# A change to a kernel

A Trainium2 kernel in Tile for eight cores. Each change is traced through the code before it is run; then its result is given, and at the end why.

## The reference

~~~python
import numpy as np
import jax
import jax.numpy as jnp
def _softmax(x, axis=-1):
    return jax.nn.softmax(x, axis=axis)
def _gelu(x):
    return jax.nn.gelu(x, approximate=True)
def _silu(x):
    return jax.nn.silu(x)
def _sigmoid(x):
    return jax.nn.sigmoid(x)
def _layernorm(x, axis=-1, eps=1e-05):
    m = jnp.mean(x, axis=axis, keepdims=True)
    v = jnp.var(x, axis=axis, keepdims=True)
    return (x - m) / jnp.sqrt(v + eps)
def _scatter_add(tgt, idx, src, axis=0):
    return tgt.at[idx].add(src)
def _segment_sum(src, seg, n):
    return jax.ops.segment_sum(src, seg, n)
kernel_name = 'mk_macaron_d1_jaxref_r4_257eb4'
def setup_float32(seed: int=0):
    np.random.seed(seed)
    _w = jnp.asarray
    def _L0_attn_setup():
        import jax, jax.numpy as jnp
        import numpy as np
        MASK_VAL = -1000000000.0
        D_MODEL = 256
        N_HEADS = 16
        key = jax.random.key(0)
        ks = jax.random.split(key, 7)
        b, n, d = (2, 512, D_MODEL)
        def xavier(k, shape):
            fan_in, fan_out = (shape[1], shape[0])
            lim = float(np.sqrt(6.0 / (fan_in + fan_out)))
            return jax.random.uniform(k, shape, jnp.float32, -lim, lim)
        return {'x': jax.random.normal(ks[0], (b, n, d), jnp.float32), 'Wq': xavier(ks[1], (d, d)), 'bq': jnp.zeros((d,), jnp.float32), 'Wkv': xavier(ks[2], (2 * d, d)), 'bkv': jnp.zeros((2 * d,), jnp.float32), 'Wo': xavier(ks[3], (d, d)), 'bo': jnp.zeros((d,), jnp.float32)}
    _L0_attn_in = _L0_attn_setup()
    def _L0_ffn_setup():
        import jax, jax.numpy as jnp
        import numpy as np
        CAPACITY_FACTOR = 1.25
        key = jax.random.key(0)
        ks = jax.random.split(key, 6)
        B, S, H, E = (4, 1024, 256, 8)
        scale = 1.0 / np.sqrt(H)
        return {'tokens': jax.random.normal(ks[0], (B, S, H), dtype=jnp.float32), 'gate_w': jax.random.normal(ks[1], (E, H), dtype=jnp.float32) * scale, 'w1': jax.random.normal(ks[2], (E, H, H), dtype=jnp.float32) * scale, 'b1': jax.random.normal(ks[3], (E, H), dtype=jnp.float32) * 0.01, 'w2': jax.random.normal(ks[4], (E, H, H), dtype=jnp.float32) * scale, 'b2': jax.random.normal(ks[5], (E, H), dtype=jnp.float32) * 0.01}
    _L0_ffn_in = _L0_ffn_setup()
    _d = {'L0_attn_x': _L0_attn_in['x'], 'L0_attn_Wq': _L0_attn_in['Wq'], 'L0_attn_bq': _L0_attn_in['bq'], 'L0_attn_Wkv': _L0_attn_in['Wkv'], 'L0_attn_bkv': _L0_attn_in['bkv'], 'L0_attn_Wo': _L0_attn_in['Wo'], 'L0_attn_bo': _L0_attn_in['bo'], 'L0_ffn_gate_w': _L0_ffn_in['gate_w'], 'L0_ffn_w1': _L0_ffn_in['w1'], 'L0_ffn_b1': _L0_ffn_in['b1'], 'L0_ffn_w2': _L0_ffn_in['w2'], 'L0_ffn_b2': _L0_ffn_in['b2']}
    _x0 = _d['L0_attn_x']
    _d['L0_attn_x'] = jax.random.normal(jax.random.fold_in(jax.random.key(0), 1), (8, 1024, 256), dtype=_x0.dtype)
    del _x0
    return _d
def reference_float32(L0_attn_x, L0_attn_Wq, L0_attn_bq, L0_attn_Wkv, L0_attn_bkv, L0_attn_Wo, L0_attn_bo, L0_ffn_gate_w, L0_ffn_w1, L0_ffn_b1, L0_ffn_w2, L0_ffn_b2):
    def _L0_attn_ref(x, Wq, bq, Wkv, bkv, Wo, bo):
        import jax, jax.numpy as jnp
        import numpy as np
        MASK_VAL = -1000000000.0
        D_MODEL = 256
        N_HEADS = 16
        b, n, d = x.shape
        h = N_HEADS
        hd = d // h
        scale = hd ** (-0.5)
        q = x @ Wq.T + bq
        kv = x @ Wkv.T + bkv
        k, v = jnp.split(kv, 2, axis=-1)
        def to_heads(t):
            return t.reshape(b, n, h, hd).transpose(0, 2, 1, 3)
        q, k, v = (to_heads(q), to_heads(k), to_heads(v))
        dots = jnp.einsum('bhid,bhjd->bhij', q * scale, k)
        causal = jnp.triu(jnp.ones((n, n), bool), k=1)
        dots = jnp.where(causal, MASK_VAL, dots)
        attn = jax.nn.softmax(dots, axis=-1)
        out = jnp.einsum('bhij,bhjd->bhid', attn, v)
        out = out.transpose(0, 2, 1, 3).reshape(b, n, d)
        return out @ Wo.T + bo
    def _L0_ffn_ref(tokens, gate_w, w1, b1, w2, b2):
        import jax, jax.numpy as jnp
        import numpy as np
        CAPACITY_FACTOR = 1.25
        B, S, H = tokens.shape
        E = gate_w.shape[0]
        N = B * S
        cap = int(CAPACITY_FACTOR * N / E)
        x = tokens.reshape(N, H)
        probs = jax.nn.softmax(x @ gate_w.T, axis=-1)
        top2_w, top2_idx = jax.lax.top_k(probs, 2)
        a_e = top2_idx.reshape(-1)
        a_w = top2_w.reshape(-1)
        tok_id = jnp.arange(2 * N) // 2
        counts = jnp.bincount(a_e, length=E)
        keep = counts <= cap
        valid = keep[a_e]
        onehot = jax.nn.one_hot(a_e, E, dtype=jnp.int32)
        pos = jnp.take_along_axis(jnp.cumsum(onehot, axis=0) - 1, a_e[:, None], axis=1)[:, 0]
        p = jnp.where(valid, jnp.minimum(pos, cap - 1), cap)
        x_a = x[tok_id]
        buf = jnp.zeros((E, cap + 1, H), dtype=x.dtype).at[a_e, p].set(x_a)
        h = jax.nn.silu(jnp.einsum('ech,efh->ecf', buf, w1) + b1[:, None, :])
        y = jnp.einsum('ecf,egf->ecg', h, w2) + b2[:, None, :]
        contrib = y[a_e, p] * (a_w * valid.astype(x.dtype))[:, None]
        out = contrib.reshape(N, 2, H).sum(axis=1)
        return out.reshape(B, S, H)
    x = L0_attn_x
    x = x + 0.5 * _L0_ffn_ref(_layernorm(x, axis=-1), L0_ffn_gate_w, L0_ffn_w1, L0_ffn_b1, L0_ffn_w2, L0_ffn_b2)
    x = x + _L0_attn_ref(_layernorm(x, axis=-1), L0_attn_Wq, L0_attn_bq, L0_attn_Wkv, L0_attn_bkv, L0_attn_Wo, L0_attn_bo)
    x = x + 0.5 * _L0_ffn_ref(_layernorm(x, axis=-1), L0_ffn_gate_w, L0_ffn_w1, L0_ffn_b1, L0_ffn_w2, L0_ffn_b2)
    return x
_drawn_inputs = setup_float32
def setup_float32(seed=0):
    import zlib
    import numpy as np
    out = dict(_drawn_inputs(seed))
    spreads = {'L0_attn_bq': (0.0, 0.8), 'L0_attn_bkv': (0.0, 0.1), 'L0_attn_bo': (0.0, 0.1)}
    factors = {}
    for name, (base, spread) in spreads.items():
        noise = np.random.default_rng([zlib.crc32(name.encode()), seed]).standard_normal(out[name].shape)
        drawn = base * np.exp(spread * noise) if base else spread * noise
        out[name] = jnp.asarray(drawn.astype(out[name].dtype))
    for name, factor in factors.items():
        out[name] = (out[name] * factor).astype(out[name].dtype)
    return out
def setup_inputs():
    return {k: jnp.asarray(v).astype(jnp.bfloat16) for k, v in setup_float32(0).items()}
def reference(**inputs):
    out = reference_float32(**{k: v.astype(jnp.float32) for k, v in inputs.items()})
    return jax.tree.map(lambda v: v.astype(jnp.bfloat16), out)
~~~

## The kernel

This version passes the check below.

~~~python
from concourse import mybir, bass
from concourse.masks import make_identity
BF = mybir.dt.bfloat16
F32 = mybir.dt.float32
I32 = mybir.dt.int32
AF = mybir.ActivationFunctionType
ALU = mybir.AluOpType
AX = mybir.AxisListType
RANKS = [list(range(8))]
EPS = 1e-5
CAP = 1280.0
def input_shard_spec():
    return {"L0_attn_x": (("core_a", "core_b", "hbm"), None, None)}
class K:
    pass
CHUNKS = [[0, 1], [2, 3], [4, 5], [6, 7]]
CH = {t: (c, i) for c, ts in enumerate(CHUNKS) for i, t in enumerate(ts)}
def load_all(k):
    nc, c = k.nc, k.const
    ins = k.ins
    k.xs = [c.tile([128, len(ts), 256], BF, name=f"xs{i}") for i, ts in enumerate(CHUNKS)]
    k.wq = c.tile([128, 2, 256], BF, name="wq")
    k.wk = c.tile([128, 2, 256], BF, name="wk")
    k.wv = c.tile([128, 2, 256], BF, name="wv")
    k.wo = c.tile([128, 2, 256], BF, name="wo")
    k.gate = c.tile([8, 256], BF, name="gate")
    k.brow = c.tile([1, 4, 256], BF, name="brow")
    warm = c.tile([1, 2], F32, name="warm")
    nc.vector.memset(warm[:], 0.0)
    k.wkv_in = ins["L0_attn_Wkv"][:, :].rearrange("(o p) i -> p o i", p=128)
    nc.scalar.dma_start(out=k.wq[:], in_=ins["L0_attn_Wq"][:, :].rearrange("(o p) i -> p o i", p=128))
    load_x(k, 0)
    nc.sync.dma_start(out=k.wk[:], in_=k.wkv_in[:, 0:2])
    nc.scalar.dma_start(out=k.brow[:, 0, :], in_=ins["L0_attn_bq"][None, :])
    nc.sync.dma_start(out=k.brow[:, 1:3, :], in_=ins["L0_attn_bkv"][None, :].rearrange("o (a d) -> o a d", a=2))
    nc.scalar.activation(warm[:], warm[:], AF.Exp)
    load_x(k, 1)
    nc.sync.dma_start(out=k.wv[:], in_=k.wkv_in[:, 2:4])
def load_x(k, c):
    a, b = 128 * CHUNKS[c][0], 128 * CHUNKS[c][-1] + 128
    k.nc.sync.dma_start(out=k.xs[c][:], in_=k.ins["L0_attn_x"][0, a:b, :].rearrange("(t p) d -> p t d", p=128))
def load_late(k, what):
    nc, ins = k.nc, k.ins
    if what in (2, 3):
        nc.vector.memset(k.xs[what][:, 0, 0:2], 0.0)
        load_x(k, what)
        return
    nc.vector.memset(k.gate[:, 0:2], 0.0)
    nc.vector.memset(k.wo[:, 0, 0:2], 0.0)
    nc.sync.dma_start(out=k.gate[:], in_=ins["L0_ffn_gate_w"][:, :])
    nc.sync.dma_start(out=k.wo[:], in_=ins["L0_attn_Wo"][:, :].rearrange("(o p) i -> p o i", p=128))
    nc.sync.dma_start(out=k.brow[:, 3, :], in_=ins["L0_attn_bo"][None, :])
def constants(k):
    nc, c = k.nc, k.const
    k.zer = c.tile([128, 512], BF, name="zer")
    nc.vector.memset(k.zer[:], 0.0)
    k.ident = c.tile([128, 128], BF, name="ident")
    make_identity(nc, k.ident[:])
    k.hsel = c.tile([128, 8], BF, name="hsel")
    nc.gpsimd.memset(k.hsel[:], 1.0)
    nc.gpsimd.affine_select(out=k.hsel[:], in_=k.hsel[:], compare_op=ALU.is_ge, fill=0.0, base=0, pattern=[[-16, 8]], channel_multiplier=1)
    nc.gpsimd.affine_select(out=k.hsel[:], in_=k.hsel[:], compare_op=ALU.is_ge, fill=0.0, base=15, pattern=[[16, 8]], channel_multiplier=-1)
    k.mhalf = c.tile([128, 2], F32, name="mhalf")
    nc.vector.memset(k.mhalf[:], -0.5)
    k.ones = c.tile([128, 256], BF, name="ones")
    nc.vector.memset(k.ones[:], 1.0)
    k.fail = c.tile([128, 4], BF, name="fail")
    nc.vector.memset(k.fail[:], 0.0)
    k.cm1 = c.tile([128, 8], F32, name="cm1")
    k.cm2 = c.tile([128, 8], F32, name="cm2")
    nc.vector.memset(k.cm1[:], 0.0)
    nc.vector.memset(k.cm2[:], 0.0)
    k.rstd = {}
    k.l1s = c.tile([128, 8, 8], F32, name="l1s")
    for n, w in (("wqT", 256), ("wkT", 256), ("wvT", 256), ("woT", 264), ("wgl", 8)):
        setattr(k, n, c.tile([128, 2, w], BF, name=n))
def masks(k):
    nc, c = k.nc, k.const
    k.mask = c.tile([128, 192], BF, name="mask")
    nc.gpsimd.memset(k.mask[:], 1.0)
    for (p0, c0) in ((0, 0), (64, 0), (64, 64), (0, 128)):
        nc.gpsimd.affine_select(out=k.mask[p0:p0 + 64, c0:c0 + 64], in_=k.mask[p0:p0 + 64, c0:c0 + 64],
                                compare_op=ALU.is_ge, fill=0.0, base=0, pattern=[[1, 64]], channel_multiplier=-1)
def v_consts(k):
    nc, c = k.nc, k.const
    for i, ts in enumerate(CHUNKS):
        v = named(k, [128, len(ts), 24, 17], f"v{i}")
        nc.gpsimd.memset(v[:, :, :, 16], 1.0)
        vz = named(k, [128, len(ts), 8, 2, 17], f"vz{i}")
        nc.gpsimd.memset(vz[64:128, :, :, 0, :], 0.0)
        nc.gpsimd.memset(vz[0:64, :, :, 1, :], 0.0)
def bias_cols(k):
    k.hsel2 = k.const.tile([128, 8], BF, name="hsel2")
    k.nc.gpsimd.tensor_scalar(out=k.hsel2[:], in0=k.hsel[:], scalar1=10.25, scalar2=None, op0=ALU.mult)
def block_mask(k):
    nc, c = k.nc, k.const
    k.bm = c.tile([128, 8, 128], BF, name="bm")
    nc.vector.tensor_copy(k.bm[:], k.hsel[:].unsqueeze(2).to_broadcast([128, 8, 128]))
def named(k, shape, name):
    if name not in k.names:
        k.names[name] = k.const.tile(shape, BF, name=name)
    return k.names[name]
def psA(k, shape=(128, 512), dtype=F32):
    return k.pA.tile(list(shape), dtype, name="A", tag="A")
def psC(k):
    return k.pC.tile([128, 512], F32, name="C", tag="C")
def psS(k, shape=(128, 2, 512), dtype=F32):
    return k.pS.tile(list(shape), dtype, name="S", tag="S")
def weights_T(k, src, dst, ps, eng="act"):
    nc = k.nc
    for db in range(2):
        for ob in range(2):
            nc.tensor.transpose(ps[:, db * 256 + ob * 128: db * 256 + ob * 128 + 128], src[:, ob, db * 128:db * 128 + 128], k.ident[:])
    (nc.scalar.copy if eng == "act" else nc.vector.tensor_copy)(dst[:].rearrange("p d o -> p (d o)"), ps[:, 0:512])
def weights_rest(k):
    nc, c = k.nc, k.const
    gf = c.tile([8, 256], F32, name="gf")
    gm = c.tile([8, 1], F32, name="gm")
    nc.vector.tensor_reduce(out=gm[:], in_=k.gate[:], op=ALU.add, axis=AX.X)
    nc.vector.tensor_scalar(out=gm[:], in0=gm[:], scalar1=1.0 / 256.0, scalar2=None, op0=ALU.mult)
    nc.vector.tensor_scalar(out=gf[:], in0=k.gate[:], scalar1=gm[:, 0:1], scalar2=None, op0=ALU.subtract)
    ghl = c.tile([8, 2, 256], BF, name="ghl")
    nc.vector.tensor_copy(ghl[:, 0, :], gf[:])
    nc.vector.tensor_sub(ghl[:, 1, :], gf[:], ghl[:, 0, :])
    pg = psA(k, (128, 1024), BF)
    for i in range(2):
        for db in range(2):
            nc.tensor.transpose(pg[:, (i * 2 + db) * 8:(i * 2 + db) * 8 + 8], ghl[:, i, db * 128:db * 128 + 128], k.ident[0:8, 0:8])
    k.gT = c.tile([128, 2, 2, 8], BF, name="gT")
    nc.vector.tensor_copy(k.gT[:].rearrange("p a b e -> p (a b e)"), pg[:, 0:32])
def weights_out(k):
    nc, c = k.nc, k.const
    ps = psA(k, (128, 1024), BF)
    for fb in range(2):
        for ob in range(2):
            nc.tensor.transpose(ps[:, fb * 256 + ob * 128: fb * 256 + ob * 128 + 128],
                                k.wo[:, ob, fb * 128:fb * 128 + 128], k.ident[:])
    nc.vector.tensor_copy(k.woT[:, :, 0:256], ps[:, 0:512].rearrange("p (f o) -> p f o", f=2))
def weights_out2(k):
    nc, c = k.nc, k.const
    pw = psA(k)
    for fb in range(2):
        n = 0
        for ob in range(2):
            for i in range(2):
                nc.tensor.matmul(pw[:, fb * 8:fb * 8 + 8], k.wo[:, ob, fb * 128:fb * 128 + 128], k.gT[:, i, ob, :],
                                 start=(n == 0), stop=(n == 3))
                n += 1
    for i in range(2):
        for b in range(2):
            nc.tensor.matmul(pw[:, 16 + i * 2 + b:17 + i * 2 + b], k.brow[:, 2 + i, b * 128:b * 128 + 128], k.ones[0:1, 0:1],
                             start=True, stop=True)
    wgf = c.tile([128, 2, 8], F32, name="wgf")
    bcol = k.bcol = c.tile([128, 4], BF, name="bcol")
    nc.vector.tensor_copy(wgf[:].rearrange("p a e -> p (a e)"), pw[:, 0:16])
    nc.vector.tensor_copy(bcol[:], pw[:, 16:20])
    nc.vector.tensor_copy(k.woT[:, :, 256:264], wgf[:])
    nc.vector.tensor_sub(k.wgl[:], wgf[:], k.woT[:, :, 256:264])
def weights_out3(k):
    nc, c = k.nc, k.const
    bcol = k.bcol
    pc = psA(k)
    nc.tensor.matmul(pc[0:1, 0:256], k.ones[0:1, 0:1], k.brow[:, 3, :], start=True, stop=False)
    nc.tensor.matmul(pc[0:1, 256:264], bcol[:, 2:3], k.gT[:, 0, 0, :], start=False, stop=False)
    nc.tensor.matmul(pc[0:1, 256:264], bcol[:, 3:4], k.gT[:, 0, 1, :], start=False, stop=False)
    nc.tensor.matmul(pc[0:1, 256:264], bcol[:, 2:3], k.gT[:, 1, 0, :], start=False, stop=False)
    nc.tensor.matmul(pc[0:1, 256:264], bcol[:, 3:4], k.gT[:, 1, 1, :], start=False, stop=False)
    for fb in range(2):
        nc.tensor.matmul(pc[0:1, 256:264], bcol[:, fb:fb + 1], k.wgl[:, fb, :], start=False, stop=False)
        nc.tensor.matmul(pc[0:1, 0:264], bcol[:, fb:fb + 1], k.woT[:, fb, :], start=False, stop=(fb == 1))
    cf = c.tile([1, 264], F32, name="cf")
    k.crow = c.tile([1, 2, 264], BF, name="crow")
    nc.vector.tensor_copy(cf[:], pc[0:1, 0:264])
    nc.vector.tensor_copy(k.crow[:, 0, :], cf[:])
    nc.vector.tensor_sub(k.crow[:, 1, :], cf[:], k.crow[:, 0, :])
def weights_out4(k):
    nc, c = k.nc, k.const
    pb = psA(k)
    nc.tensor.matmul(pb[:, 0:264], k.ones[0:1, 0:128], k.crow[:, 0, :], start=True, stop=False)
    nc.tensor.matmul(pb[:, 0:264], k.ones[0:1, 0:128], k.crow[:, 1, :], start=False, stop=True)
    k.cb = c.tile([128, 264], F32, name="cb")
    nc.vector.tensor_copy(k.cb[:], pb[:, 0:264])
def ln_stats(k, c):
    nc, w = k.nc, k.work
    n = len(CHUNKS[c])
    xs = k.xs[c]
    mv = k.const.tile([128, n, 2], F32, name=f"mv{c}")
    ve = k.const.tile([128, n], F32, name=f"ve{c}")
    st = w.tile([128, n, 6], F32, name="st")
    for t in range(n):
        nc.vector.bn_stats(out=st[:, t, :], in_=xs[:, t, :])
    for t in range(n):
        nc.vector.bn_aggr(out=mv[:, t, :], in_=st[:, t, :])
    nc.vector.tensor_scalar(out=ve[:], in0=mv[:, :, 1], scalar1=EPS, scalar2=None, op0=ALU.add)
    rstd = k.const.tile([128, n], F32, name=f"rstd{c}")
    k.rstd[c] = rstd
    nc.gpsimd.tensor_tensor(out=rstd[:], in0=ve[:], in1=k.mhalf[:, 0:n], op=ALU.pow)
    k.mv[c], k.ve[c] = mv, ve
def ln_apply(k, c, eng=None):
    n = len(CHUNKS[c])
    xs, mv = k.xs[c], k.mv[c]
    xn = k.const.tile([128, n, 256], BF, name=f"xn{c}")
    for t in range(n):
        (eng or k.nc.vector).tensor_scalar(out=xn[:, t, :], in0=xs[:, t, :], scalar1=mv[:, t, 0:1], scalar2=k.rstd[c][:, t:t + 1],
                                           op0=ALU.subtract, op1=ALU.mult)
    k.xn[c] = xn
def xn_transpose(k, c, px):
    nc = k.nc
    n = len(CHUNKS[c])
    xn = k.xn[c]
    for t in range(n):
        for db in range(2):
            nc.tensor.transpose(px[:, db * 128 * n + t * 128:db * 128 * n + t * 128 + 128], xn[:, t, db * 128:db * 128 + 128], k.ident[:])
    xT = k.const.tile([128, 2, 128 * n], BF, name=f"xT{c}")
    nc.vector.tensor_copy(xT[:], px[:, 0:256 * n].rearrange("p (d n) -> p d n", d=2))
    k.xT[c] = xT
def qk_mm(k, c, which, ps):
    nc = k.nc
    m = 128 * len(CHUNKS[c])
    wT = (k.wqT, k.wkT)[which]
    for g in range(2):
        o = ps[:, g * m:g * m + m]
        nc.tensor.matmul(o, k.brow[:, which, 128 * g:128 * g + 128], k.ones[0:1, 0:m], start=True, stop=False)
        for db in range(2):
            nc.tensor.matmul(o, wT[:, db, 128 * g:128 * g + 128], k.xT[c][:, db, :], start=False, stop=(db == 1))
def qk_evac(k, c, which, ps, act=False):
    m = 128 * len(CHUNKS[c])
    dst = named(k, [128, 2, m], f"{'qk'[which]}T{c}")
    (k.qT, k.kT)[which][c] = dst
    src = ps[:, 0:2 * m].rearrange("p (g n) -> p g n", g=2)
    (k.nc.scalar.copy if act else k.nc.vector.tensor_copy)(dst[:], src)
def qk_part(k, c, which, ps, act=False):
    qk_mm(k, c, which, ps)
    qk_evac(k, c, which, ps, act)
def qb_piece(k, t, g, eng):
    c, i = CH[t]
    qb = named(k, [128, 2, 8, 128], f"qB{t}")
    eng.tensor_tensor(out=qb[:, g], in0=k.qT[c][:, g, 128 * i:128 * i + 128].unsqueeze(1).to_broadcast([128, 8, 128]),
                      in1=k.bm[:], op=ALU.mult)
    k.qB[t] = qb
def make_qb(k, t, mask, engs):
    c, i = CH[t]
    qb = named(k, [128, 2, 8, 128], f"qB{t}")
    for g in range(2):
        engs[g].tensor_tensor(out=qb[:, g], in0=k.qT[c][:, g, 128 * i:128 * i + 128].unsqueeze(1).to_broadcast([128, 8, 128]),
                              in1=mask[:], op=ALU.mult)
    k.qB[t] = qb
def v_tile(k, c, t, eng):
    nc = k.nc
    n = len(CHUNKS[c])
    xT = k.xT[c]
    v = named(k, [128, n, 24, 17], f"v{c}")
    k.v[c] = v
    wodd = k.wvT[:].rearrange("p d (q s j) -> p d q s j", s=2, j=16)
    ps = psA(k)
    for db in range(2):
        nc.tensor.matmul(ps[:, 0:256], xT[:, db, t * 128:t * 128 + 128], k.wvT[:, db, :], start=(db == 0), stop=(db == 1))
    for half in range(2):
        src = t * 128 + 64 * (1 - half)
        for db in range(2):
            nc.tensor.matmul(ps[64 * half:64 * half + 64, 256:384], xT[:, db, src:src + 64], wodd[:, db, :, 1, :],
                             start=(db == 0), stop=(db == 1))
    src = ps[:, 0:384].rearrange("p (h j) -> p h j", j=16)
    if eng is nc.scalar:
        eng.copy(v[:, t, :, 0:16], src)
    else:
        eng.tensor_copy(v[:, t, :, 0:16], src)
    vz = named(k, [128, n, 8, 2, 17], f"vz{c}")
    k.vz[c] = vz
    nc.gpsimd.tensor_copy(vz[0:64, t, :, 0, :], v[0:64, t, 0:16:2, :])
    nc.gpsimd.tensor_copy(vz[64:128, t, :, 1, :], v[64:128, t, 16:24, :])
def gate1(k, c):
    nc, w = k.nc, k.work
    xT = k.xT[c]
    ps = psA(k)
    ts = CHUNKS[c]
    std = w.tile([128, 2], F32, name="std")
    nc.vector.tensor_mul(std[:, 0:len(ts)], k.ve[c][:], k.rstd[c][:])
    for t in range(len(ts)):
        m = 0
        for db in range(2):
            for i in range(2):
                nc.tensor.matmul(ps[:, 8 * t:8 * t + 8], xT[:, db, t * 128:t * 128 + 128], k.gT[:, i, db, :],
                                 start=(m == 0), stop=(m == 3))
                m += 1
    lg = w.tile([128, 2, 8], F32, name="lg")
    nc.vector.tensor_copy(lg[:, 0:len(ts)].rearrange("p t e -> p (t e)"), ps[:, 0:8 * len(ts)])
    for t in range(len(ts)):
        m8 = w.tile([128, 8], F32, name="m8")
        nc.vector.max(out=m8[:], in_=lg[:, t, :])
        nc.vector.scalar_tensor_tensor(out=k.cm1[:], in0=lg[:, t, :], scalar=m8[:, 1:2], in1=k.cm1[:], op0=ALU.is_ge, op1=ALU.add)
        nc.vector.tensor_scalar(out=k.l1s[:, ts[t], :], in0=lg[:, t, :], scalar1=std[:, t:t + 1], scalar2=None, op0=ALU.mult)
def keep_warm(k, ps, n):
    for _ in range(n):
        k.nc.tensor.matmul(ps, k.zer[:, 0:128], k.zer[:, 0:ps.shape[1]], start=True, stop=True)
def make_sets():
    sets = []
    for t in range(8):
        kinds = [("full", kt) for kt in range(t)]
        kinds.insert(max(t - 1, 0) if t > 1 else t, ("diag", t))
        if t == 7:
            sets += [(t, kind, g, kt) for g in range(2) for kind, kt in kinds]
        else:
            sets += [(t, kind, g, kt) for kind, kt in kinds for g in range(2)]
    return sets
def scores_mm(k, t, kind, g, kt):
    nc = k.nc
    S = psS(k)
    c, i = CH[kt]
    ks = k.kT[c][:, g, 128 * i:128 * i + 128]
    if kind == "full":
        for b in range(2):
            nc.tensor.matmul(S[:, b, :], ks, k.qB[t][:, g, 4 * b:4 * b + 4].rearrange("p h n -> p (h n)"), start=True, stop=True)
        return S
    for step in range(4):
        for b in range(2):
            qv = k.qB[t][:, g, 4 * b:4 * b + 4].rearrange("p (a s) n -> p a s n", s=2)
            Sv = S[:, b, 0:384].rearrange("p (a n) -> p a n", a=2)
            if step == 0:
                nc.tensor.matmul(Sv[0:64, :, 0:128], ks[:, 0:64], qv[:, :, 0, :], start=True, stop=True)
            elif step == 1:
                nc.tensor.matmul(Sv[64:128, :, 64:128], ks[:, 64:128], qv[:, :, 0, 64:128], start=True, stop=True)
            elif step == 2:
                nc.tensor.matmul(Sv[0:64, :, 128:192], ks[:, 64:128], qv[:, :, 1, 64:128], start=True, stop=True)
            else:
                o = Sv[64:128].rearrange("p a (b n) -> p a b n", b=3)[:, :, 0:3:2, :]
                nc.tensor.matmul(o, ks[:, 0:64], qv[:, :, 1, :].rearrange("p a (b n) -> p a b n", b=2), start=True, stop=True)
    return S
def scores_exp(k, t, kind, g, kt, S):
    nc = k.nc
    P = k.pp.tile([128, 2, 512], BF, name="P", tag="P")
    w = 512 if kind == "full" else 384
    nc.scalar.activation(P[:, :, 0:w], S[:, :, 0:w], AF.Exp, scale=k.scale.get(t, 0.25))
    return P
def diag_mask(k, P):
    pv = P[:, :, 0:384].rearrange("p b (c n) -> p b c n", c=2)
    k.nc.vector.tensor_tensor(out=pv, in0=pv, in1=k.mask[:].unsqueeze(1).unsqueeze(1).to_broadcast([128, 2, 2, 192]), op=ALU.mult)
def get_acc(k, t):
    if t not in k.acc:
        a = psC(k)
        k.acc[t] = a
        k.nc.tensor.matmul(a[:, 0:272], k.zer[:, 0:128], k.zer[:, 0:272], start=True, stop=False, skip_group_check=True)
    return k.acc[t]
def emit_pv(k, t, kind, g, kt, P):
    nc = k.nc
    acc = get_acc(k, t)
    c, i = CH[kt]
    v = k.v[c][:, i]
    def mm(out, lhsT, rhs):
        nc.tensor.matmul(out, lhsT, rhs, start=False, stop=False, skip_group_check=True)
    if kind == "full":
        for j in range(8):
            h = 8 * g + j
            mm(acc[:, 17 * h:17 * h + 17], P[:, j // 4, 128 * (j % 4):128 * (j % 4) + 128], v[:, h, :])
    else:
        for j in range(4):
            q = 4 * g + j
            o = 192 * (j % 2)
            b = j // 2
            mm(acc[0:64, 34 * q:34 * q + 34], P[:, b, o:o + 64], k.vz[c][:, i, q].rearrange("p s j -> p (s j)"))
            mm(acc[64:128, 34 * q:34 * q + 17], P[:, b, o + 64:o + 128], v[:, 2 * q, :])
            mm(acc[64:128, 34 * q + 17:34 * q + 34], P[:, b, o + 128:o + 192], v[:, 16 + q, :])
def finish_norm(k, t, acc=None, gs=(0, 1)):
    nc, w = k.nc, k.work
    if acc is None:
        acc = k.acc.pop(t) if 1 in gs else k.acc[t]
    a, b = 8 * gs[0], 8 * gs[-1] + 8
    av = acc[:, 0:272].rearrange("p (h j) -> p h j", h=16)
    rs = w.tile([128, 16], F32, name="rs")
    nc.vector.reciprocal(rs[:, a:b], av[:, a:b, 16])
    on = named(k, [128, 256], f"on{t}")
    nc.vector.tensor_tensor(out=on[:, 16 * a:16 * b].rearrange("p (h j) -> p h j", j=16), in0=av[:, a:b, 0:16],
                            in1=rs[:, a:b].unsqueeze(2).to_broadcast([128, b - a, 16]), op=ALU.mult)
    k.on[t] = on
def norm_mm(k, c, sq, ps):
    nc = k.nc
    m = 0
    for i in range(2):
        for which in range(2):
            for g in range(2):
                nc.tensor.matmul(ps[:, 8 * m:8 * m + 8], sq[:, which, g, 128 * i:128 * i + 128], (k.hsel, k.hsel2)[which][:],
                                 start=True, stop=True)
                m += 1
    junk = k.work.tile([128, 64], BF, name="junk")
    nc.vector.tensor_scalar(out=junk[:], in0=ps[:, 0:64], scalar1=1024.0, scalar2=None, op0=ALU.is_gt, op1=ALU.max,
                            accum_out=k.fail[:, c:c + 1])
def norm_scale(k, c, ps, one):
    nc = k.nc
    for i in range(c + 1):
        nc.tensor.matmul(ps[:, 64:65], k.ones[:, 0:128], k.fail[:, i:i + 1], start=(i == 0), stop=(i == c))
    s = k.const.tile([128, 1], F32, name=f"scale{c}")
    nc.vector.tensor_scalar(out=s[:], in0=ps[:, 64:65], scalar1=0.0, scalar2=one, op0=ALU.is_le, op1=ALU.mult)
    return s
def scale_q(k, c, ps):
    s = norm_scale(k, c, ps, 1.0)
    k.nc.vector.tensor_scalar(out=k.qT[c][:], in0=k.qT[c][:], scalar1=s[:, 0:1], scalar2=None, op0=ALU.mult)
def squares(k, c):
    sq = k.work.tile([128, 2, 2, 256], BF, name="sq")
    for which, src in enumerate((k.qT[c], k.kT[c])):
        k.nc.vector.tensor_tensor(out=sq[:, which], in0=src[:], in1=src[:], op=ALU.mult)
    return sq
def flag_exchange(k):
    nc, w, cc = k.nc, k.work, k.cc
    cat = w.tile([128, 16], BF, name="cat")
    anyf = w.tile([128, 1], F32, name="anyf")
    nc.vector.tensor_reduce(out=anyf[:], in_=k.fail[:], op=ALU.max, axis=AX.X)
    nc.vector.scalar_tensor_tensor(out=cat[:, 0:8], in0=anyf[:].to_broadcast([128, 8]), scalar=-32768.0, in1=k.cm1[:],
                                   op0=ALU.mult, op1=ALU.add)
    nc.vector.tensor_copy(cat[:, 8:16], k.cm2[:])
    ps = psA(k)
    nc.tensor.matmul(ps[:, 0:16], k.ones[:, 0:128], cat[:], start=True, stop=True)
    mine = w.tile([128, 16], F32, name="mine")
    nc.vector.tensor_copy(mine[:], ps[:, 0:16])
    inc = cc.remote_dma_broadcast_einops(k.call[:], mine[:], remote_sem=cc.sems[8], repeat="R p f -> S p R f")
    cc.wait_inc(cc.sems[8], inc, acquire=[k.call[:]])
def flag_value(k):
    nc, w = k.nc, k.work
    k.tot = k.const.tile([1, 16], F32, name="tot")
    k.le = k.const.tile([1, 2, 8], I32, name="le")
    k.fi = k.const.tile([1, 4], I32, name="fi")
    nc.vector.tensor_reduce(out=k.tot[:], in_=k.call[0:1].rearrange("p r e -> p e r"), op=ALU.add, axis=AX.X)
    nc.vector.tensor_scalar(out=k.le[:].rearrange("p a e -> p (a e)"), in0=k.tot[:], scalar1=CAP, scalar2=None, op0=ALU.is_le)
    nc.vector.tensor_reduce(out=k.fi[:, 0:1], in_=k.le[:].rearrange("p a e -> p (a e)"), op=ALU.max, axis=AX.X)
    nc.vector.tensor_reduce(out=k.fi[:, 1:2], in_=k.le[:, 0, :], op=ALU.max, axis=AX.X)
    return nc.values_load(k.fi[0:1, 0:1], min_val=0, max_val=1)
def slow_path(k):
    nc, tc, ins = k.nc, k.tc, k.ins
    with tc.sbuf_pool(name="sc", bufs=1) as sc, tc.sbuf_pool(name="sw", bufs=2) as sw:
        k.sc, k.sw = sc, sw
        k.identf = sc.tile([128, 128], F32, name="identf")
        nc.vector.tensor_copy(k.identf[:], k.ident[:])
        k.negm = sc.tile([128, 128], F32, name="negm")
        nc.gpsimd.memset(k.negm[:], 0.0)
        nc.gpsimd.affine_select(out=k.negm[:], in_=k.negm[:], compare_op=ALU.is_ge, fill=-4e9, base=0, pattern=[[-1, 128]],
                                channel_multiplier=1)
        slow_weights(k)
        x0 = sc.tile([128, 8, 256], F32, name="x0")
        for t in range(8):
            nc.vector.tensor_copy(x0[:, t, :], k.xo[t][:, 0:256])
        hard = nc.values_load(k.fi[0:1, 1:2], min_val=0, max_val=1)
        with tc.If(hard > 0):
            for t in range(8):
                c, i = CH[t]
                nc.vector.tensor_copy(x0[:, t, :], k.xs[c][:, i, :])
            slow_moe(k, x0, 0)
            slow_attention(k, x0)
        slow_moe(k, x0, 1)
        xf = sc.tile([128, 8 * 256], BF, name="xf")
        nc.vector.tensor_copy(xf[:], x0[:].rearrange("p t d -> p (t d)"))
        with tc.collective(replica_groups=RANKS, shared_outs=[b[:] for b in k.ball], sems=8) as cc:
            for t in range(8):
                ball = k.ball[t]
                inc = cc.remote_dma_broadcast_einops(ball[:], xf[:, 256 * t:256 * t + 256], remote_sem=cc.sems[t],
                                                     repeat="R p f -> S p R f")
                cc.wait_inc(cc.sems[t], inc, acquire=[ball[:]])
                nc.sync.dma_start(out=k.out[:, t * 128:t * 128 + 128, :].rearrange("r p d -> p r d"), in_=ball[:])
def slow_weights(k):
    nc, sc, sw, ins = k.nc, k.sc, k.sw, k.ins
    pg = psA(k, (128, 1024), BF)
    for db in range(2):
        nc.tensor.transpose(pg[:, 8 * db:8 * db + 8], k.gate[:, db * 128:db * 128 + 128], k.ident[0:8, 0:8])
    k.gTf = sc.tile([128, 2, 8], F32, name="gTf")
    nc.vector.tensor_copy(k.gTf[:].rearrange("p a e -> p (a e)"), pg[:, 0:16])
    b1 = sc.tile([8, 256], BF, name="b1")
    nc.sync.dma_start(out=b1[:], in_=ins["L0_ffn_b1"][:, :])
    pb = psA(k, (128, 1024), BF)
    for fb in range(2):
        nc.tensor.transpose(pb[:, 8 * fb:8 * fb + 8], b1[:, fb * 128:fb * 128 + 128], k.ident[0:8, 0:8])
    k.b1T = sc.tile([128, 2, 8], F32, name="b1T")
    nc.vector.tensor_copy(k.b1T[:].rearrange("p a e -> p (a e)"), pb[:, 0:16])
def expert_weights(k, e):
    nc, sw = k.nc, k.sw
    wT = sw.tile([128, 2, 2, 256], BF, name="wT")
    for layer, name in enumerate(("L0_ffn_w1", "L0_ffn_w2")):
        raw = sw.tile([128, 2, 256], BF, name="raw")
        nc.sync.dma_start(out=raw[:], in_=k.ins[name][e].rearrange("(o p) i -> p o i", p=128))
        ps = psA(k, (128, 1024), BF)
        for ib in range(2):
            for ob in range(2):
                nc.tensor.transpose(ps[:, ib * 256 + ob * 128:ib * 256 + ob * 128 + 128], raw[:, ob, ib * 128:ib * 128 + 128], k.ident[:])
        nc.vector.tensor_copy(wT[:, layer], ps[:, 0:512].rearrange("p (i o) -> p i o", i=2))
    return wT
def slow_ln(k, x, name, f32):
    nc, sc, sw = k.nc, k.sc, k.sw
    xTb = sc.tile([128, 2, 1024], BF, name=f"xTb{name}", tag="xTb")
    xTf = sc.tile([128, 2, 1024], F32, name="xTf", tag="xTf") if f32 else None
    for t in range(8):
        st = sw.tile([128, 6], F32, name="sst")
        mv = sw.tile([128, 2], F32, name="smv")
        rs = sw.tile([128, 2], F32, name="srs")
        xn = sw.tile([128, 256], F32, name="sxn")
        nc.vector.bn_stats(out=st[:], in_=x[:, t, :])
        nc.vector.bn_aggr(out=mv[:], in_=st[:])
        nc.vector.tensor_scalar(out=rs[:, 0:1], in0=mv[:, 1:2], scalar1=EPS, scalar2=None, op0=ALU.add)
        nc.gpsimd.tensor_tensor(out=rs[:, 1:2], in0=rs[:, 0:1], in1=k.mhalf[:, 0:1], op=ALU.pow)
        nc.vector.tensor_scalar(out=xn[:], in0=x[:, t, :], scalar1=mv[:, 0:1], scalar2=rs[:, 1:2], op0=ALU.subtract, op1=ALU.mult)
        ps = psA(k)
        for db in range(2):
            nc.tensor.transpose(ps[:, db * 128:db * 128 + 128], xn[:, db * 128:db * 128 + 128], k.identf[:])
        src = ps[:, 0:256].rearrange("p (d n) -> p d n", d=2)
        nc.vector.tensor_copy(xTb[:, :, t * 128:t * 128 + 128], src)
        if f32:
            nc.vector.tensor_copy(xTf[:, :, t * 128:t * 128 + 128], src)
    return xTb, xTf
def slow_moe(k, x, layer):
    nc, tc, sc, sw = k.nc, k.tc, k.sc, k.sw
    xTb, xTf = slow_ln(k, x, f"m{layer}", True)
    pr = sc.tile([128, 8, 8], F32, name=f"pr{layer}")
    cm = sc.tile([128, 8], F32, name=f"scm{layer}")
    nc.vector.memset(cm[:], 0.0)
    for t in range(8):
        ps = psA(k)
        for db in range(2):
            nc.tensor.matmul(ps[:, 0:8], xTf[:, db, t * 128:t * 128 + 128], k.gTf[:, db, :], start=(db == 0), stop=(db == 1))
        lg = sw.tile([128, 8], F32, name="slg")
        m8 = sw.tile([128, 8], F32, name="sm8")
        ex = sw.tile([128, 8], F32, name="sex")
        s = sw.tile([128, 4], F32, name="ssum")
        nc.vector.tensor_copy(lg[:], ps[:, 0:8])
        nc.vector.max(out=m8[:], in_=lg[:])
        nc.vector.tensor_scalar(out=s[:, 0:1], in0=m8[:, 0:1], scalar1=-1.0, scalar2=None, op0=ALU.mult)
        nc.scalar.activation(ex[:], lg[:], AF.Exp, bias=s[:, 0:1])
        nc.vector.tensor_reduce(out=s[:, 1:2], in_=ex[:], op=ALU.add, axis=AX.X)
        nc.vector.reciprocal(s[:, 2:3], s[:, 1:2])
        nc.vector.tensor_scalar(out=s[:, 3:4], in0=s[:, 2:3], scalar1=0.5, scalar2=None, op0=ALU.mult)
        top = sw.tile([128, 8], F32, name="stop")
        nc.vector.tensor_scalar(out=top[:], in0=lg[:], scalar1=m8[:, 1:2], scalar2=None, op0=ALU.is_ge)
        nc.vector.tensor_add(cm[:], cm[:], top[:])
        nc.vector.scalar_tensor_tensor(out=pr[:, t, :], in0=ex[:], scalar=s[:, 3:4], in1=top[:], op0=ALU.mult, op1=ALU.mult)
    cb = sw.tile([128, 8], BF, name="scb")
    nc.vector.tensor_copy(cb[:], cm[:])
    ps = psA(k)
    nc.tensor.matmul(ps[:, 0:8], k.ones[:, 0:128], cb[:], start=True, stop=True)
    mine = sc.tile([128, 8], F32, name=f"mine{layer}")
    every = sc.tile([128, 8, 8], F32, name=f"every{layer}")
    nc.vector.tensor_copy(mine[:], ps[:, 0:8])
    with tc.collective(replica_groups=RANKS, shared_outs=[every[:]], sems=1) as cc:
        inc = cc.remote_dma_broadcast_einops(every[:], mine[:], remote_sem=cc.sems[0], repeat="R p f -> S p R f")
        cc.wait_inc(cc.sems[0], inc, acquire=[every[:]])
    keep = sc.tile([128, 8], F32, name=f"keep{layer}")
    nc.vector.tensor_reduce(out=keep[:], in_=every[:].rearrange("p r e -> p e r"), op=ALU.add, axis=AX.X)
    nc.vector.tensor_scalar(out=keep[:], in0=keep[:], scalar1=CAP, scalar2=None, op0=ALU.is_le)
    nc.vector.tensor_tensor(out=pr[:], in0=pr[:], in1=keep[:].unsqueeze(1).to_broadcast([128, 8, 8]), op=ALU.mult)
    kept = sc.tile([1, 8], I32, name=f"kept{layer}")
    nc.vector.tensor_copy(kept[:], keep[0:1, :])
    for e in range(8):
        on = nc.values_load(kept[0:1, e:e + 1], min_val=0, max_val=1)
        with tc.If(on > 0):
            slow_expert(k, x, xTb, pr, e)
def slow_expert(k, x, xTb, pr, e):
    nc, sw = k.nc, k.sw
    wT = expert_weights(k, e)
    b2 = sw.tile([1, 256], BF, name="b2")
    nc.sync.dma_start(out=b2[:], in_=k.ins["L0_ffn_b2"][e:e + 1, :])
    for half in range(2):
        hT = sw.tile([128, 2, 512], BF, name="hT")
        for fb in range(2):
            ps = psA(k)
            for db in range(2):
                nc.tensor.matmul(ps[:], wT[:, 0, db, fb * 128:fb * 128 + 128], xTb[:, db, half * 512:half * 512 + 512],
                                 start=(db == 0), stop=(db == 1))
            hb = sw.tile([128, 512], F32, name="hb")
            u = sw.tile([128, 512], F32, name="hu")
            nc.vector.tensor_scalar(out=hb[:], in0=ps[:], scalar1=k.b1T[:, fb, e:e + 1], scalar2=None, op0=ALU.add)
            nc.vector.tensor_scalar(out=u[:], in0=hb[:], scalar1=-1.0, scalar2=80.0, op0=ALU.mult, op1=ALU.min)
            nc.scalar.activation(u[:], u[:], AF.Exp)
            nc.vector.tensor_scalar(out=u[:], in0=u[:], scalar1=1.0, scalar2=None, op0=ALU.add)
            nc.vector.reciprocal(u[:], u[:])
            nc.vector.tensor_tensor(out=hT[:, fb, :], in0=hb[:], in1=u[:], op=ALU.mult)
        for i in range(4):
            t = 4 * half + i
            ps = psA(k)
            nc.tensor.matmul(ps[:, 0:256], k.ones[0:1, 0:128], b2[:], start=True, stop=False)
            for fb in range(2):
                nc.tensor.matmul(ps[:, 0:256], hT[:, fb, i * 128:i * 128 + 128], wT[:, 1, fb, :], start=False, stop=(fb == 1))
            nc.vector.scalar_tensor_tensor(out=x[:, t, :], in0=ps[:, 0:256], scalar=pr[:, t, e:e + 1], in1=x[:, t, :],
                                           op0=ALU.mult, op1=ALU.add)
def slow_attention(k, x):
    nc, sc, sw = k.nc, k.sc, k.sw
    xTb, _ = slow_ln(k, x, "a", False)
    for c, ts in enumerate(CHUNKS):
        k.xT[c] = xTb[:, :, 128 * ts[0]:128 * ts[-1] + 128]
        qk_part(k, c, 0, psA(k))
        qk_part(k, c, 1, psA(k))
        for i, t in enumerate(ts):
            qb_piece(k, t, 0, nc.vector)
            qb_piece(k, t, 1, nc.vector)
            v_tile(k, c, i, nc.vector)
    for t in range(8):
        acc = psC(k)
        n = 128 * t + 128
        for h in range(16):
            g, j = h // 8, h % 8
            S = psS(k)[:].rearrange("p b n -> p (b n)")
            for c, ts in enumerate(CHUNKS):
                if ts[0] > t:
                    break
                a, b = 128 * ts[0], 128 * min(ts[-1], t) + 128
                nc.tensor.matmul(S[:, a:b], k.qB[t][:, g, j, :], k.kT[c][:, g, 0:b - a], start=True, stop=True)
            sb = sw.tile([128, 1024], F32, name="sb")
            if t:
                nc.vector.tensor_copy(sb[:, 0:n - 128], S[:, 0:n - 128])
            nc.vector.tensor_tensor(out=sb[:, n - 128:n], in0=S[:, n - 128:n], in1=k.negm[:], op=ALU.add)
            m = sw.tile([128, 2], F32, name="smax")
            nc.vector.tensor_reduce(out=m[:, 0:1], in_=sb[:, 0:n], op=ALU.max, axis=AX.X)
            nc.vector.tensor_scalar(out=m[:, 1:2], in0=m[:, 0:1], scalar1=-0.25, scalar2=None, op0=ALU.mult)
            P = sw.tile([128, 1024], BF, name="sP")
            nc.scalar.activation(P[:, 0:n], sb[:, 0:n], AF.Exp, bias=m[:, 1:2], scale=0.25)
            pt = psA(k, (128, 1024), BF)
            for kt in range(t + 1):
                nc.tensor.transpose(pt[:, kt * 128:kt * 128 + 128], P[:, kt * 128:kt * 128 + 128], k.ident[:])
            pT = sw.tile([128, 1024], BF, name="sPT")
            nc.vector.tensor_copy(pT[:, 0:n], pt[:, 0:n])
            for kt in range(t + 1):
                c, i = CH[kt]
                nc.tensor.matmul(acc[:, 17 * h:17 * h + 17], pT[:, kt * 128:kt * 128 + 128], k.v[c][:, i, h, :],
                                 start=(kt == 0), stop=(kt == t))
        finish_norm(k, t, acc)
        finish_T(k, t)
        oT = k.oT.pop(t)
        pj = psA(k)
        for fb in range(2):
            nc.tensor.matmul(pj[:, 0:256], oT[:, fb, :], k.woT[:, fb, 0:256], start=(fb == 0), stop=(fb == 1))
        nc.vector.tensor_tensor(out=x[:, t, :], in0=pj[:, 0:256], in1=x[:, t, :], op=ALU.add)
        nc.vector.tensor_tensor(out=x[:, t, :], in0=k.cb[:, 0:256], in1=x[:, t, :], op=ALU.add)
def residual(k, t):
    c, i = CH[t]
    k.xcb[t] = k.work.tile([128, 256], F32, name="xcb")
    k.nc.gpsimd.tensor_tensor(out=k.xcb[t][:], in0=k.xs[c][:, i, :], in1=k.cb[:, 0:256], op=ALU.add)
    k.nc.gpsimd.tensor_tensor(out=k.l1s[:, t, :], in0=k.l1s[:, t, :], in1=k.cb[:, 256:264], op=ALU.add)
def finish_T(k, t):
    nc, w = k.nc, k.work
    of = k.on.pop(t)
    pt = psA(k, (128, 1024), BF)
    for fb in range(2):
        nc.tensor.transpose(pt[:, fb * 128:fb * 128 + 128], of[:, fb * 128:fb * 128 + 128], k.ident[:])
    oT = w.tile([128, 2, 128], BF, name="oT")
    nc.vector.tensor_copy(oT[:].rearrange("p a n -> p (a n)"), pt[:, 0:256])
    k.oT[t] = oT
def finish_out(k, t):
    nc, w = k.nc, k.work
    oT = k.oT.pop(t)
    pj = psA(k)
    nc.tensor.matmul(pj[:, 0:264], oT[:, 0, :], k.woT[:, 0, :], start=True, stop=False)
    for fb in range(2):
        nc.tensor.matmul(pj[:, 256:264], oT[:, fb, :], k.wgl[:, fb, :], start=False, stop=False, skip_group_check=True)
    nc.tensor.matmul(pj[:, 0:264], oT[:, 1, :], k.woT[:, 1, :], start=False, stop=True)
    xo = k.const.tile([128, 256], BF, name=f"xo{t}")
    nc.vector.tensor_tensor(out=xo[:], in0=pj[:, 0:256], in1=k.xcb[t][:], op=ALU.add)
    ball = k.ball[t]
    k.xo[t] = xo
    cc = k.cc
    inc = cc.remote_dma_broadcast_einops(ball[:], xo[:], remote_sem=cc.sems[t], repeat="R p f -> S p R f")
    cc.wait_inc(cc.sems[t], inc, acquire=[ball[:]])
    nc.sync.dma_start(out=k.out[:, t * 128:t * 128 + 128, :].rearrange("r p d -> p r d"), in_=ball[:])
    lg = w.tile([128, 8], F32, name="lg2")
    nc.vector.tensor_tensor(out=lg[:], in0=pj[:, 256:264], in1=k.l1s[:, t, :], op=ALU.add)
    m8 = w.tile([128, 8], F32, name="m8")
    nc.vector.max(out=m8[:], in_=lg[:])
    nc.vector.scalar_tensor_tensor(out=k.cm2[:], in0=lg[:], scalar=m8[:, 1:2], in1=k.cm2[:], op0=ALU.is_ge, op1=ALU.add)
    if t == 7:
        flag_exchange(k)
def prologue(k, emit):
    nc = k.nc
    V, G, ACT = nc.vector, nc.gpsimd, nc.scalar
    SB = lambda: psS(k, (128, 2, 1024), BF)[:, 0, :]
    A = lambda: psA(k, (128, 1024), BF)
    constants(k)
    warm = psC(k)
    keep_warm(k, warm[:], 5)
    ln_stats(k, 0)
    weights_T(k, k.wq, k.wqT, A())
    weights_T(k, k.wk, k.wkT, SB())
    bias_cols(k)
    block_mask(k)
    ln_apply(k, 0)
    masks(k)
    keep_warm(k, warm[:], 3)
    xn_transpose(k, 0, SB())
    ln_stats(k, 1)
    v_consts(k)
    q0, k0 = psA(k), psC(k)
    keep_warm(k, k0[:], 1)
    qk_mm(k, 0, 0, q0)
    qk_mm(k, 0, 1, k0)
    sq0 = k.work.tile([128, 2, 2, 256], BF, name="sq")
    nc.scalar.activation(sq0[:, 0].rearrange("p g n -> p (g n)"), q0[:], AF.Square)
    qk_evac(k, 0, 0, q0)
    nc.scalar.activation(sq0[:, 1].rearrange("p g n -> p (g n)"), k0[:], AF.Square)
    qk_evac(k, 0, 1, k0, act=True)
    qb_piece(k, 0, 0, V)
    nps = psS(k)[:, 0, :]
    norm_mm(k, 0, sq0, nps)
    S = scores_mm(k, *k.sets[0])
    qb_piece(k, 0, 1, V)
    s = norm_scale(k, 0, nps, 0.25)
    k.scale[0] = k.scale[1] = s[:, 0:1]
    k.pend[0] = scores_exp(k, *k.sets[0], S)
    emit(1)
    ln_apply(k, 1, G)
    qb_piece(k, 1, 0, V)
    emit(2)
    qb_piece(k, 1, 1, V)
    xn_transpose(k, 1, A())
    emit(3)
    q1, k1 = psA(k), psC(k)
    qk_mm(k, 1, 0, q1)
    qk_mm(k, 1, 1, k1)
    qk_evac(k, 1, 0, q1)
    qk_evac(k, 1, 1, k1, act=True)
    emit(4)
    sq1 = squares(k, 1)
    nps = psA(k)
    norm_mm(k, 1, sq1, nps)
    weights_T(k, k.wv, k.wvT, psS(k, (128, 2, 1024), BF)[:, 0, :])
    scale_q(k, 1, nps)
    qb_piece(k, 2, 0, V)
    qb_piece(k, 2, 1, V)
    qb_piece(k, 3, 0, G)
    qb_piece(k, 3, 1, G)
    emit(5)
    load_late(k, 2)
    load_late(k, 3)
    load_late(k, "rest")
def attention(k):
    nc = k.nc
    V, G, ACT = nc.vector, nc.gpsimd, nc.scalar
    k.sets = sets = make_sets()
    jobs = {}
    A = lambda: psA(k, (128, 1024), BF)
    def emit(i):
        k.pend[i] = scores_exp(k, *sets[i], scores_mm(k, *sets[i]))
    def at(i, f, *a, **kw):
        jobs.setdefault(i, []).append(lambda: f(*a, **kw))
    first = 8
    pv = {}
    for i, (t, kind, g, kt) in enumerate(sets):
        j = i + (3 if kind == "full" else 4)
        j = max(j, first + i // 2)
        pv.setdefault(j, []).append(i)
        if kind == "diag":
            at(max(i + 3, 6), lambda i=i: diag_mask(k, k.pend[i]))
    def project(c, i):
        st = {}
        at(i, ln_apply, k, c)
        at(i + 1, lambda: xn_transpose(k, c, A()))
        at(i + 2, lambda: qk_part(k, c, 0, psA(k)))
        at(i + 3, lambda: qk_part(k, c, 1, psA(k)))
        def n1():
            st["sq"] = squares(k, c)
            st["ps"] = psA(k)
            norm_mm(k, c, st["sq"], st["ps"])
        at(i + 4, n1)
        at(i + 5, lambda: scale_q(k, c, st["ps"]))
        a, b = CHUNKS[c]
        at(i + 6, qb_piece, k, a, 0, V)
        at(i + 7, qb_piece, k, a, 1, V)
        at(i + 6, qb_piece, k, b, 0, G)
        at(i + 6, qb_piece, k, b, 1, G)
    at(6, v_tile, k, 0, 0, V)
    at(6, v_tile, k, 0, 1, V)
    at(7, v_tile, k, 1, 0, V)
    at(8, v_tile, k, 1, 1, V)
    at(8, ln_stats, k, 2)
    project(2, 9)
    at(16, weights_rest, k)
    at(17, weights_out, k)
    at(18, weights_out2, k)
    at(19, weights_out3, k)
    at(20, weights_out4, k)
    at(21, v_tile, k, 2, 0, V)
    at(22, v_tile, k, 2, 1, V)
    at(24, gate1, k, 0)
    at(27, gate1, k, 1)
    at(30, gate1, k, 2)
    at(31, ln_stats, k, 3)
    project(3, 32)
    at(38, v_tile, k, 3, 0, V)
    at(39, v_tile, k, 3, 1, V)
    at(40, gate1, k, 3)
    outs = {0: 25, 1: 28, 2: 41, 3: 43, 4: 45, 5: 47}
    for t in range(8):
        last = max(i for i, s in enumerate(sets) if s[0] == t)
        end = [j for j in pv if last in pv[j]][0]
        o = outs.get(t, end + 1)
        at(o, residual, k, t)
        at(o, finish_T, k, t)
        at(o + 1, finish_out, k, t)
    prologue(k, emit)
    for i in range(6, 80):
        if i < len(sets):
            emit(i)
        for j in pv.get(i, ()):
            t, kind, g, kt = sets[j]
            emit_pv(k, t, kind, g, kt, k.pend.pop(j))
            last = max(n for n, s in enumerate(sets) if s[0] == t)
            if j == last:
                finish_norm(k, t, None, (1,) if t == 7 else (0, 1))
            elif t == 7 and j == last - 8:
                finish_norm(k, t, None, (0,))
        for f in jobs.get(i, ()):
            f()
def kernel(tc, ins, outs):
    nc = tc.nc
    k = K()
    k.nc, k.tc, k.ins, k.out = nc, tc, ins, outs[0]
    k.names, k.xo, k.mv, k.vz, k.pend = {}, {}, {}, {}, {}
    k.qB, k.kT, k.acc, k.xT, k.xn, k.ve, k.v, k.on, k.oT, k.qT, k.scale, k.xcb = [{} for _ in range(12)]
    ET = mybir.EngineType
    with tc.sbuf_pool(name="const", bufs=1) as k.const, tc.sbuf_pool(name="work", bufs=3) as k.work, \
            tc.psum_pool(name="pS", bufs=3) as k.pS, tc.psum_pool(name="pA", bufs=1) as k.pA, \
            tc.psum_pool(name="pC", bufs=1) as k.pC:
        load_all(k)
        k.ball = [k.const.tile([128, 8, 256], BF, name=f"ball{t}") for t in range(8)]
        k.call = k.const.tile([128, 8, 16], F32, name="call")
        with tc.sbuf_pool(name="pp", bufs=12) as k.pp, \
                tc.collective(replica_groups=RANKS, shared_outs=[b[:] for b in k.ball] + [k.call[:]], sems=9) as k.cc:
            with tc.manual_schedule(engines={ET.PE, ET.Activation, ET.DVE, ET.Pool}):
                attention(k)
            flag = flag_value(k)
        with tc.If(flag > 0):
            slow_path(k)
~~~

## The check

Each version is built for the chip and then run in the instruction-level simulator with its race detector on. The run must end, and the outputs must be finite and agree with the reference within bounds. A version can fail by a data race, a semaphore race, a deadlock, NaN or inf, wrong values, a read of memory that it has not written, or a refusal by the build. The simulator fills memory that was never written with NaN and refuses most reads of bytes that still belong to an earlier tile. Tile gives a tile its slot at its first write; tiles of one tag take their slots in the order in which the code first writes them, while other ready work may be reordered; a deadlock over slots is found when the kernel is built.

## Change 1, to the kernel above

~~~diff
--- before.py
+++ after.py
@@ -204,7 +204,7 @@
         (eng or k.nc.vector).tensor_scalar(out=xn[:, t, :], in0=xs[:, t, :], scalar1=mv[:, t, 0:1], scalar2=k.rstd[c][:, t:t + 1],
                                            op0=ALU.subtract, op1=ALU.mult)
     k.xn[c] = xn
-def xn_transpose(k, c, px):
+def xn_transpose(k, c, px, act=False):
     nc = k.nc
     n = len(CHUNKS[c])
     xn = k.xn[c]
@@ -212,17 +212,20 @@
         for db in range(2):
             nc.tensor.transpose(px[:, db * 128 * n + t * 128:db * 128 * n + t * 128 + 128], xn[:, t, db * 128:db * 128 + 128], k.ident[:])
     xT = k.const.tile([128, 2, 128 * n], BF, name=f"xT{c}")
-    nc.vector.tensor_copy(xT[:], px[:, 0:256 * n].rearrange("p (d n) -> p d n", d=2))
+    (nc.scalar.copy if act else nc.vector.tensor_copy)(xT[:], px[:, 0:256 * n].rearrange("p (d n) -> p d n", d=2))
     k.xT[c] = xT
+def qk_bias(k, c, which, ps):
+    m = 128 * len(CHUNKS[c])
+    for g in range(2):
+        k.nc.tensor.matmul(ps[:, g * m:g * m + m], k.brow[:, which, 128 * g:128 * g + 128], k.ones[0:1, 0:m],
+                           start=(g == 0), stop=False, skip_group_check=True)
 def qk_mm(k, c, which, ps):
-    nc = k.nc
     m = 128 * len(CHUNKS[c])
     wT = (k.wqT, k.wkT)[which]
     for g in range(2):
-        o = ps[:, g * m:g * m + m]
-        nc.tensor.matmul(o, k.brow[:, which, 128 * g:128 * g + 128], k.ones[0:1, 0:m], start=True, stop=False)
         for db in range(2):
-            nc.tensor.matmul(o, wT[:, db, 128 * g:128 * g + 128], k.xT[c][:, db, :], start=False, stop=(db == 1))
+            k.nc.tensor.matmul(ps[:, g * m:g * m + m], wT[:, db, 128 * g:128 * g + 128], k.xT[c][:, db, :], start=False,
+                               stop=(db == 1), skip_group_check=True)
 def qk_evac(k, c, which, ps, act=False):
     m = 128 * len(CHUNKS[c])
     dst = named(k, [128, 2, m], f"{'qk'[which]}T{c}")
@@ -230,6 +233,7 @@
     src = ps[:, 0:2 * m].rearrange("p (g n) -> p g n", g=2)
     (k.nc.scalar.copy if act else k.nc.vector.tensor_copy)(dst[:], src)
 def qk_part(k, c, which, ps, act=False):
+    qk_bias(k, c, which, ps)
     qk_mm(k, c, which, ps)
     qk_evac(k, c, which, ps, act)
 def qb_piece(k, t, g, eng):
@@ -674,45 +678,47 @@
     bias_cols(k)
     block_mask(k)
     ln_apply(k, 0)
+    ln_stats(k, 1)
     masks(k)
+    v_consts(k)
     keep_warm(k, warm[:], 3)
     xn_transpose(k, 0, SB())
-    ln_stats(k, 1)
-    v_consts(k)
     q0, k0 = psA(k), psC(k)
-    keep_warm(k, k0[:], 1)
+    qk_bias(k, 0, 0, q0)
+    qk_bias(k, 0, 1, k0)
     qk_mm(k, 0, 0, q0)
     qk_mm(k, 0, 1, k0)
+    ln_apply(k, 1)
+    xn_transpose(k, 1, SB(), act=True)
+    qk_evac(k, 0, 0, q0)
     sq0 = k.work.tile([128, 2, 2, 256], BF, name="sq")
-    nc.scalar.activation(sq0[:, 0].rearrange("p g n -> p (g n)"), q0[:], AF.Square)
-    qk_evac(k, 0, 0, q0)
     nc.scalar.activation(sq0[:, 1].rearrange("p g n -> p (g n)"), k0[:], AF.Square)
+    nc.vector.tensor_tensor(out=sq0[:, 0], in0=k.qT[0][:], in1=k.qT[0][:], op=ALU.mult)
     qk_evac(k, 0, 1, k0, act=True)
     qb_piece(k, 0, 0, V)
     nps = psS(k)[:, 0, :]
     norm_mm(k, 0, sq0, nps)
-    S = scores_mm(k, *k.sets[0])
-    qb_piece(k, 0, 1, V)
     s = norm_scale(k, 0, nps, 0.25)
     k.scale[0] = k.scale[1] = s[:, 0:1]
-    k.pend[0] = scores_exp(k, *k.sets[0], S)
+    emit(0)
+    qb_piece(k, 0, 1, V)
     emit(1)
-    ln_apply(k, 1, G)
     qb_piece(k, 1, 0, V)
+    q1, k1 = psA(k), psC(k)
+    qk_bias(k, 1, 0, q1)
+    qk_bias(k, 1, 1, k1)
+    qk_mm(k, 1, 0, q1)
+    qk_mm(k, 1, 1, k1)
     emit(2)
     qb_piece(k, 1, 1, V)
-    xn_transpose(k, 1, A())
-    emit(3)
-    q1, k1 = psA(k), psC(k)
-    qk_mm(k, 1, 0, q1)
-    qk_mm(k, 1, 1, k1)
     qk_evac(k, 1, 0, q1)
     qk_evac(k, 1, 1, k1, act=True)
-    emit(4)
+    emit(3)
     sq1 = squares(k, 1)
     nps = psA(k)
     norm_mm(k, 1, sq1, nps)
-    weights_T(k, k.wv, k.wvT, psS(k, (128, 2, 1024), BF)[:, 0, :])
+    emit(4)
+    weights_T(k, k.wv, k.wvT, psC(k)[:].bitcast(BF))
     scale_q(k, 1, nps)
     qb_piece(k, 2, 0, V)
     qb_piece(k, 2, 1, V)
~~~

### Trace

1. Hunks in order.
 - `xn_transpose` gains `act`; the `xT{c}` copy can run on ScalarE.
 - `qk_bias` is split from `qk_mm`: bias matmuls for g=0,1 into one PSUM tile, `start=(g == 0)`; `qk_mm` uses `start=False` throughout.
 - `qk_part` calls both.
 - In the prologue, `ln_stats(k, 1)` and `v_consts` move up; `keep_warm(k, k0[:], 1)` goes.
 - `ln_apply(k, 1)` moves to VectorE; xn1 is transposed into a tag S tile.
 - `sq0[:, 0]` is computed on VectorE from `qT[0]`.
 - `emit(0)` replaces the separate scores and exp; q1/k1 and emits 2 to 4 are reordered.
 - `wvT` is transposed through `psC(k)[:].bitcast(BF)`.

2. Bias accumulation. Can `start=False` at g=1 add to stale data? m = 128*2 = 256, so g=0 covers columns 0..255 and g=1 columns 256..511, together 512 fp32 = 2 KiB, one bank. The Trainium skill's PSUM page states that a `first_mm` matmul clears the written bits of the whole bank on the quadrants it writes; the output has 128 partitions, so all four. At g=0 the bits clear and columns 0..255 are overwritten and set. At g=1 the bits are clear, so columns 256..511 are overwritten and set. The four `qk_mm` matmuls then find set bits and add. No second `start=True` falls in the bank between: q0 and k0 sit in different banks (tags A and C), and `qk_bias(q0)`, `qk_bias(k0)`, `qk_mm(q0)`, `qk_mm(k0)` touch only their own. The sum is bias plus two products, as before.

3. `qk_part` callers. `project` for c=2,3 and `slow_attention` all go through `qk_part`, which now calls `qk_bias` first on the same `ps`. The only direct `qk_mm` callers are the prologue's two pairs, each preceded by `qk_bias`. No caller is left without its bias or its clear.

4. Operands of `qk_bias`. `k.brow[:, which, ...]` is row 0 (bq, loaded on the scalar queue) or row 1 (first half of bkv, loaded by `brow[:, 1:3, :]`). `k.ones[0:1, 0:256]` is memset in `constants`. All are written before the first read under these names, and Tile tracks the DMAs.

5. Tag A, one slot. First writes in order: `A()` for wq, q0, q1, nps, then `v_tile` at job 6. q0's only reader is now `qk_evac(k, 0, 0, q0)` on VectorE, placed before `qk_bias(k, 1, 0, q1)`. q1 is evacuated before `norm_mm` writes nps. nps is last touched in `scale_q`, before the first `v_tile`. Does anything ask for A while q0 is open? xn1's transpose now takes `SB()`, so no cycle.

6. Tag C, one slot. Order: warm, k0, k1, the wv tile, then `get_acc`. warm's last `keep_warm` precedes k0. k0 has readers `Square` and the ScalarE evacuation, both before k1's bias. k1 is copied by ScalarE before `emit(3)`; the wv transposes come after `emit(4)`. The first accumulator appears at i=8 or later (`first = 8`), after the wv copy. Each release precedes the next first write in program order, so a held engine order cannot cycle here.

7. Tag S, three slots of two banks. Sequence: wk (slot 0), xn0 (1), xn1 (2), nps (0), emit 0 (1), emit 1 (2), emit 2 (0), emit 3 (1), emit 4 (2). nps reuses slot 0 after wk's copy. Emit 0 needs slot 1, whose reader is the xT0 copy, long past. Emit 1 needs slot 2, released by ScalarE's xT1 copy, which precedes `emit(0)`'s exp. Emit 2 needs slot 0, released by the `tensor_scalar` writing s; that precedes `emit(0)`. Emits 3 and 4 wait on exps 0 and 1. This closes in the printed order.

8. Engine crossings. VectorE runs `ln_apply(1)` before the q0 evacuation and so waits on Pool's `pow` for rstd1. That `pow` is queued before `masks` and `v_consts`, and needs ve1 from earlier VectorE work. PE transposes xn1 after `qk_mm(k0)`; ScalarE then copies xT1, squares k0 and evacuates it. Nothing earlier in these streams depends on anything later.

9. ScalarE copy of xT1. The PSUM input is bf16 and the destination is SBUF. The skill's PSUM page allows reads of any dtype at element alignment; the narrow-write limit concerns PSUM destinations only. `px[:, 0:512]` is written by four 128-column transposes (n=2, db=0,1), and the output is [128,2,256]. Shapes agree.

10. `sq0[:, 0]`. VectorE reads `k.qT[0]`, set by the `qk_evac` just above, shape [128,2,256], matching the slice. Could the value shift matter? q is rounded to bf16 before squaring, as `squares` does for later chunks; the result only feeds a threshold at 1024. `norm_mm` reads both halves after they are written.

11. Emit contents. `make_sets` gives 0,1 = t0 diag g0,g1; 2,3 = t1 full kt0 g0,g1; 4,5 = t1 diag. Emit 0 needs `qB[0]` g0 (made before) and `k.scale[0]` (set before). Emit 1 follows `qb_piece(k, 0, 1, V)`; emit 2 follows `qb_piece(k, 1, 0, V)`; emit 3 follows `qb_piece(k, 1, 1, V)`. All take `kT[0]` only, since tile 1 is in chunk 0. `qb_piece(k, 2, ...)` still comes after `scale_q`. No query tile is read before it exists.

12. wv through the bitcast. The tile is [128,512] fp32, 2 KiB; as bf16 it is [128,1024], and the code uses columns 0..511. Transposes match the bf16 input, and each innermost run is 128 elements at an even offset, so the pairs form aligned words as the skill's PSUM page requires. `wvT` is first read by `v_tile` at job 6, after the copy. The `bitcast` method is not used elsewhere in the printed kernel; nothing printed contradicts it.

13. Forecast: the accumulations, slots and order all close. The riskiest new access is the `start=False` bias at g=1, closed by the whole-bank clear from `start=(g == 0)`; a small remainder rests on the `bitcast` view. The version is expected to pass.

Verdict before the run: it passes the check (chance of passing: 86 in 100).

### Result

The version passed the check.

## Why change 1 passed

A near version gave wrong values:

~~~text
AssertionError: relative error 3.989785e-02 > 2e-2
assert 0.039897845515625356 < 0.02
~~~

From that version to this one:

~~~diff
--- before.py
+++ after.py
@@ -219,5 +219,5 @@
     for g in range(2):
         k.nc.tensor.matmul(ps[:, g * m:g * m + m], k.brow[:, which, 128 * g:128 * g + 128], k.ones[0:1, 0:m],
-                           start=True, stop=False, skip_group_check=True)
+                           start=(g == 0), stop=False, skip_group_check=True)
 def qk_mm(k, c, which, ps):
     m = 128 * len(CHUNKS[c])
~~~

The place most easily broken is the pair of bias matmuls in `qk_bias`. For m = 256 the g=0 output is columns 0..255 and g=1 is 256..511, together one 2 KiB bank on all four quadrants. The deciding rule is on the Trainium skill's PSUM page: a matmul with the start flag clears the written bits of the whole bank on the quadrants it writes, not only its own columns; a later matmul without the flag overwrites where the bit is clear and adds where it is set.

With `start=(g == 0)` the one clear comes first. The g=1 bias finds its bits clear and overwrites, leaving g=0's bits set, so every matmul of `qk_mm` adds.

The near version had `start=True` for both. Its g=1 bias cleared g=0's bits, so the first `start=False` matmul over columns 0..255 overwrote the bias. Heads 0 to 7 lost their q and k bias. The k bias only shifts a query's scores equally, which softmax cancels, but the drawn `L0_attn_bq` has spread 0.8, so the values move: `0.039897845515625356 < 0.02` fails, finite and wrong.

The old kernel used `start=True` per g safely because each g's two weight matmuls followed its bias before the next start.

On a chip. No chip run of this version is shown, and a pass in the simulator leaves that open.

The trace in hindsight. The forecast was right. Step 2 decided it: it placed both halves in one bank, ran the bits through g=0 and g=1, and noted that no second start falls in the bank between the first bias and `qk_mm`, exactly what the near version broke. Recounted: 512 fp32 columns fill one 2 KiB bank, tag S takes three slots of two banks, sets 0 to 5 are as listed. Step 12 left the `bitcast` view open; the pass settles that the build and simulator accept it. The pass, without a deadlock in build or run, bears out that the slot and engine orders of steps 5 to 8 close.

To carry over. When bias or seed matmuls for several column groups are hoisted ahead of the accumulating matmuls, check that only the first one in each PSUM bank and quadrant carries the start flag, since a later start clears the written bits of every group in that bank.
